# A change to a kernel

A Trainium2 kernel in raw Bass for eight cores. Each change is traced through the code before it is run; then its result is given, and at the end why.

## The inputs

From the reference program:

~~~python
kernel_name = 'mk_seq_preln_d1_jaxref_1024_ce47e1'
~~~

The reference program's inputs, by name, type and shape, before any split over the cores:

~~~text
L0_attn_x: float32 [16, 2048, 1024]
L0_attn_Wq: float32 [1024, 1024]
L0_attn_Wk: float32 [1024, 1024]
L0_attn_Wv: float32 [1024, 1024]
L0_attn_Wf1: float32 [1024, 128]
L0_attn_Wf2: float32 [128, 1024]
L0_attn_Wbeta: float32 [1024, 8]
L0_attn_Wog1: float32 [1024, 128]
L0_attn_Wog2: float32 [128, 1024]
L0_attn_norm_w: float32 [1024]
L0_attn_Wo: float32 [1024, 1024]
L0_ffn_w1: float32 [1024, 4096]
L0_ffn_b1: float32 [4096]
L0_ffn_w2: float32 [4096, 1024]
L0_ffn_b2: float32 [1024]
~~~

## The kernel

This version passes the check below. Parts that the changes do not touch are left out, as marked.

~~~python
import numpy as np
import ml_dtypes
from contextlib import ExitStack
import concourse.bass as bass
import concourse.mybir as mybir
from concourse.bass_utils import run_bass_kernel_spmd
F32 = mybir.dt.float32
BF16 = mybir.dt.bfloat16
AF = mybir.ActivationFunctionType
ALU = mybir.AluOpType
BF = ml_dtypes.bfloat16
AX = mybir.AxisListType.X
BATCH, NCORES, SEQ, D, H, HD = 16, 8, 2048, 1024, 8, 128
C, MACRO, FFN = 64, 256, 4096
# ... lines 15 to 20 left out
U = 32
# ... lines 22 to 26 left out
def build_program():
# ... lines 28 to 34 left out
    for nm, shp in (("w1", [D, FFN]), ("w2", [FFN, D])):
        wbf[nm] = nc.dram_tensor(f"wbf_{nm}", shp, BF16, kind="Internal")
# ... lines 37 to 56 left out
    with ExitStack() as ctx:
        def sb(cx, name, shape, dt=F32):
            return cx.enter_context(nc.sbuf_tensor(name, shape, dt))
        def sem(name):
            return ctx.enter_context(nc.semaphore(name))
        PS = [ctx.enter_context(nc.psum_tensor(f"PB{i}", [128, 512], F32)) for i in range(8)]
# ... lines 63 to 66 left out
        bank_full = [sem(f"bank_full{i}") for i in range(8)]
        bank_read = [sem(f"bank_read{i}") for i in range(8)]
        RING_D, RING_C = (0, 1, 2), (3, 4, 5, 6, 7)
        USE, fills, turns = {}, [0] * 8, {}
        def next_bank(ring, *key):
            turn = turns.get(ring, 0)
            turns[ring] = turn + 1
            b = ring[turn % len(ring)]
            fills[b] += 1
            USE[key] = (b, fills[b])
            return b, fills[b]
        def valid(m):
            return 0 <= m < NMA
        d_const, d_small, d_x = sem("d_const"), sem("d_small"), sem("d_x")
        d_wa, d_wb, d_nw = sem("d_wa"), sem("d_wb"), sem("d_nw")
        d_wq0, d_wk0, d_wv0 = sem("d_wq0"), sem("d_wk0"), sem("d_wv0")
        d_wqs, d_wks, d_wos = sem("d_wqs"), sem("d_wks"), sem("d_wos")
        d_stage = [sem("d_stage0"), sem("d_stage1")]
        d_wvs, d_ffn, d_vh = sem("d_wvs"), sem("d_ffn"), sem("d_vh")
# ... lines 86 to 98 stand in the diff
            Wf1 = sb(ca, "Wf1_bf", [128, 8 * HD], BF16)
            Wf2 = sb(ca, "Wf2_bf", [128, D], BF16)
# ... lines 101 to 105 left out
            rowpick = sb(ca, "rowpick", [128, 8], BF16)
            keep = sb(ca, "keep", [128, 8 * (C + 1)], BF16)
# ... lines 108 to 113 stand in the diff
            lncol = sb(ca, "lncol", [128, 32])
            q = sb(ca, "q", [128, 2048], BF16)
            k = sb(ca, "k", [128, 2048], BF16)
            v = [sb(ca, f"v{i}", [128, 2048], BF16) for i in range(2)]
            y = sb(ca, "y", [128, 2048], BF16)
            foh = [sb(ca, f"foh{i}", [128, 512], BF16) for i in range(2)]
            lam = sb(ca, "lam", [128, U * (C + 1)])
            NE = 2
            E = [sb(ca, f"E{i}", [128, 8 * (C + 1)]) for i in range(NE)]
            Bt = [sb(ca, f"Bt{i}", [128, U * 128], BF16) for i in range(2)]
            Kt = sb(ca, "Kt", [128, U * 128], BF16)
            qd = [sb(ca, f"qd{i}", [128, U * C], BF16) for i in range(2)]
            Mx = sb(ca, "Mx", [128, 2048])
            Aq = sb(ca, "Aq", [128, U * C], BF16)
            Ktm = sb(ca, "Ktm", [128, U * 128], BF16)
            TT = sb(ca, "TT", [128, U * 128], BF16)
# ... lines 130 to 137 left out
            R = sb(ca, "R", [128, 16 * 128], BF16)
            W = sb(ca, "W", [128, 16 * 128], BF16)
# ... lines 140 to 147 left out
            Mb = Mx[:].bitcast(BF16)
            xn = cNf[:].bitcast(BF16)
            cmpN, Lm = cTf[:].bitcast(BF16)[:, 0:1024], cTf[:].bitcast(BF16)[:, 1024:2048]
            po = W[:].bitcast(F32)
# ... lines 152 to 158 stand in the diff
            S3b = un(S0b[:], 128)
            def two_steps(t, lo, n):
                a = t[:]
                return bass.AP(a.tensor, a.offset + lo, [list(a.ap[0]), [C + 1, 8], [1, n], [1, 2]])
# ... lines 163 to 169 stand in the diff
                    for j in range(4):
                        u = 4 * i + j
                        t = e.matmul(PS[b][:, j * 128:(j + 1) * 128], Bt[n % 2][:, u * 128:(u + 1) * 128],
# ... lines 173 to 226 left out
            def pe_ss(e, d):
                b, n = next_bank(RING_D, "ss", d)
                e.wait_ge(bank_read[b], n - 1)
                e.wait_ge(a_sq, 4 * (d + 1))
                for s in range(2):
                    for h in range(8):
                        t = e.matmul(PS[b][:, s * 8 + h:s * 8 + h + 1],
                                     y[:, h * 256 + s * 128:h * 256 + (s + 1) * 128],
                                     onescol[:], start=True, stop=True)
                t.then_inc(bank_full[b], 1)
            def pe_fo(e, d):
                b, n = next_bank(RING_D, "fo", d)
                e.wait_ge(bank_read[b], n - 1)
                if d == 0:
                    e.wait_ge(d_small, 16 * 5)
                for i, Wt in enumerate((Wf1, Wog1)):
                    for kk in range(8):
                        t = e.matmul(PS[b][:, i * 256:(i + 1) * 256], Wt[:, kk * HD:(kk + 1) * HD],
                                     lnT[:, kk * MACRO:(kk + 1) * MACRO], start=(kk == 0), stop=(kk == 7))
                t.then_inc(bank_full[b], 1)
            def pe_v(e, d, i):
# ... lines 248 to 260 left out
            def pe_be(e, d):
                b, n = next_bank(RING_D, "be", d)
                e.wait_ge(bank_read[b], n - 1)
                for s in range(2):
                    for kk in range(8):
                        t = e.matmul(PS[b][:, s * 8:(s + 1) * 8],
                                     lnT[:, kk * MACRO + s * 128:kk * MACRO + (s + 1) * 128],
                                     Wbe[:, kk * H:(kk + 1) * H], start=(kk == 0), stop=(kk == 7))
                t.then_inc(bank_full[b], 1)
# ... lines 270 to 280 left out
            def pe_steps(e, d):
                b, n = next_bank(RING_D, "cs", d)
                e.wait_ge(bank_read[b], n - 1)
                e.wait_ge(v_c, 3 * (d + 1))
                for c in range(2):
                    t = e.matmul(PS[b][:, c * 16:(c + 1) * 16], tosteps[:, c * 128:(c + 1) * 128],
                                 ceb[:, 16:32], start=True, stop=True)
                t.then_inc(bank_full[b], 1)
            def pe_merge(e, m, nm, hp):
                b, n = next_bank(RING_C, nm, m, hp)
                e.wait_ge(bank_read[b], n - 1)
                if nm == "Z1":
# ... lines 293 to 299 stand in the diff
                    if hp == 0:
                        e.wait_ge(v_sp, 2 * m + 2)
                        e.wait_ge(a_sp, 2 * m + 1)
                elif nm == "Z2":
                    ub, un_ = USE["U1", m, hp]
                    e.wait_ge(bank_read[ub], un_)
                    if hp == 0:
                        e.wait_ge(a_sp, 2 * m + 2)
                else:
                    zb, zn = USE["Z2", m, hp]
                    e.wait_ge(bank_read[zb], zn)
                    e.wait_ge(v_t21, 4 * m + hp + 1)
                for i in range(8):
# ... lines 313 to 323 stand in the diff
                t.then_inc(bank_full[b], 1)
# ... lines 325 to 389 left out
            def pe_lt(e, m):
                e.wait_ge(v_xn, 2 * (m + 1))
                for g in range(2):
# ... lines 393 to 395 left out
                    for i in range(8):
                        kk, s = 4 * g + i // 2, i % 2
                        t = e.transpose(psb(b)[:, i * 128:(i + 1) * 128],
                                        xn[:, s * D + kk * 128:s * D + (kk + 1) * 128], IDB)
                    t.then_inc(bank_full[b], 1)
            def pe_rs(e, m):
                b, n = next_bank(RING_D, "rs", m)
                e.wait_ge(bank_read[b], n - 1)
                for h in range(8):
                    e.wait_ge(a_ysq, 4 * m + h // 2 + 1)
                    t = e.matmul(PS[b][:, 0:MACRO], rowsum[:, 127 - h:255 - h],
                                 R[:, h * MACRO:(h + 1) * MACRO], start=(h == 0), stop=(h == 7))
                t.then_inc(bank_full[b], 1)
            def pe_out(e, m):
                e.wait_ge(v_hl, 2 * (m + 1))
# ... lines 411 to 432 left out
            def pe_a(e):
# ... lines 434 to 436 left out
                for it in range(-2, NMA):
# ... lines 438 to 502 stand in the diff
                    for half in range(2):
                        c0 = s * D + half * 512
                        e.bn_stats(lncol[:, 12 * s + 6 * half:12 * s + 6 * half + 6],
# ... lines 506 to 525 left out
            def dve_M(e, n):
                sb_, sn = USE["cs", n]
                e.wait_ge(bank_read[sb_], sn)
                for i in range(8):
                    b, f = USE["M", n, i]
                    e.wait_ge(bank_full[b], f)
                    if n:
                        zb, zn = USE["Z2", n - 1, i // 2]
                        e.wait_ge(bank_full[zb], zn)
                    u = 4 * i
# ... lines 536 to 541 stand in the diff
                if n:
                    ob, on = USE["O", n - 1, 1, 1]
                    e.wait_ge(bank_full[ob], on)
# ... lines 545 to 598 left out
            def dve_scan(e, d, hp):
                sl = slice(hp * 8 * (C + 1), (hp + 1) * 8 * (C + 1))
                e.wait_ge(a_lam, 8 * d + 2 * hp + 2)
                e.tensor_tensor_scan(lam[:, sl], keep[:], lam[:, sl], 0.0, ALU.mult,
                                     ALU.add).then_inc(v_scan, 1)
            def dve_ss(e, d):
                b, n = USE["ss", d]
                e.wait_ge(bank_full[b], n)
                if d:
                    e.wait_ge(a_rv, 2 * d)
                    e.wait_ge(v_c, 3 * d)
                e.tensor_copy(ssc[:], PS[b][:, 0:16]).then_inc(bank_read[b], 1)
            def dve_c(e, d):
# ... lines 612 to 622 left out
                e.wait_ge(v_c, 3 * d + 2)
                e.tensor_scalar(ceb[:, 16:32], ceb[:, 16:32], -2.0, None, ALU.mult).then_inc(v_c, 1)
            def dve_steps(e, d):
                b, n = USE["cs", d]
                p = 32 * (d % 3)
# ... lines 628 to 635 stand in the diff
                    e.wait_ge(bank_full[b], n)
                    e.tensor_copy(TT3[0:32, us, 32:64], p3[0:32, :, 0:32])
                    e.tensor_copy(TT3[64:96, us, 96:128], p3[64:96, :, 32:64]).then_inc(bank_read[b], 1)
                    e.wait_ge(bank_read[b], n)
                    e.transpose(Tn3[32:64, us, 0:32], TT3[0:32, us, 32:64]).then_inc(v_t21, 1)
            def dve_R(e, m, c):
# ... lines 642 to 653 left out
            def dve_SO(e, m, c):
                for g in range(4):
# ... lines 656 to 659 left out
                    ss = S0f[:, g * 512:(g + 1) * 512]
                    e.tensor_tensor(ss, PS[b][:], ss, ALU.add).then_inc(bank_read[b], 1)
                    if g % 2:
                        half = g // 2
                        b, n = USE["O", m, c, half]
                        e.wait_ge(bank_full[b], n)
                        if c == 0 and half == 0:
                            gb, gn = USE["gt", m, 3]
                            e.wait_ge(bank_read[gb], gn)
                            if m:
                                ob, on = USE["wo", m - 1, 3]
                                e.wait_ge(bank_full[ob], on)
                            if valid(m + 2):
                                sb_, sn = USE["ss", m + 2]
                                e.wait_ge(bank_full[sb_], sn)
                        ya = y[:].rearrange("p (a c t) -> p a c t", c=2, t=C)[:, 8 * half:8 * half + 8, c, :]
                        ga = gate[:].rearrange("p (a c t) -> p a c t", c=2, t=C)[:, 8 * half:8 * half + 8, c, :]
                        e.scalar_tensor_tensor(ya, ga, 1.0, un(PS[b][:], C), ALU.add,
                                               ALU.mult).then_inc(bank_read[b], 1)
            def dve_hl(e, m):
                e.wait_ge(a_rms, 2 * (m + 1))
# ... lines 681 to 694 left out
            def dve_wo(e):
# ... lines 696 to 708 left out
                e.memset(TT[:], 0.0).then_inc(v_set, 1)
# ... lines 710 to 715 stand in the diff
                dve_norm(e, 0)
                dve_lt(e, 0)
                for it in range(-2, NMA):
                    m, n, d = it, it + 1, it + 2
# ... lines 720 to 769 stand in the diff
                        dve_wo(e)
            def act_ln(e, m):
                e.wait_ge(v_ln, 6 * (m + 1))
                e.activation(lncol[:, 28:30], lncol[:, 25:29:2], AF.Ln, bias=epsc[:, 0:1]).then_inc(a_ln, 1)
                e.wait_ge(a_ln, 2 * m + 1)
                if m:
                    e.wait_ge(v_xn, 2 * m)
                e.activation(lncol[:, 30:32], lncol[:, 28:30], AF.Exp, scale=-0.5).then_inc(a_ln, 1)
            def act_Kt(e, n, hp):
                b, f = USE["Kt", n, hp]
                e.wait_ge(bank_full[b], f)
                if n:
                    sb_, sn = USE["S", n - 1, 1, 3]
# ... lines 783 to 786 left out
            def act_gate(e, m):
                for hp in range(4):
                    b, n = USE["gt", m, hp]
                    e.wait_ge(bank_full[b], n)
                    if m:
                        ob, on = USE["O", m - 1, 1, hp // 2]
                        e.wait_ge(bank_read[ob], on)
                    e.activation(gate[:, hp * 512:(hp + 1) * 512], PS[b][:], AF.Tanh,
                                 scale=0.5).then_inc(bank_read[b], 1)
            def act_q(e, d, hp):
# ... lines 797 to 809 stand in the diff
                if d and hp == 0:
                    sb_, sn = USE["ss", d - 1]
                    e.wait_ge(bank_full[sb_], sn)
                    if d >= 3:
                        ob, on = USE["wo", d - 3, 3]
                        e.wait_ge(bank_full[ob], on)
                e.activation(y[:, hp * 512:(hp + 1) * 512], ks, AF.Square).then_inc(a_sq, 1)
            def act_fo(e, d):
                b, n = USE["fo", d]
                e.wait_ge(bank_full[b], n)
                if d >= 2:
                    gb, gn = USE["gt", d - 2, 3]
                    e.wait_ge(bank_full[gb], gn)
                e.copy(foh[d % 2][:], PS[b][:]).then_inc(bank_read[b], 1)
            def act_v(e, d):
                for i in range(4):
                    b, n = USE["v", d, i]
                    e.wait_ge(bank_full[b], n)
                    if d >= 2 and i == 0:
                        e.wait_ge(d_vh, 64 * (d - 1))
                    e.activation(v[d % 2][:, i * 512:(i + 1) * 512], PS[b][:], AF.Silu).then_inc(bank_read[b], 1)
            def act_be(e, d):
                b, n = USE["be", d]
                e.wait_ge(bank_full[b], n)
                if d:
                    e.wait_ge(v_c, 3 * d)
                e.activation(ceb[:, 0:16], PS[b][:, 0:16], AF.Exp, scale=-1.0).then_inc(bank_read[b], 1)
            def act_f2(e, d, hp):
                b, n = USE["f2", d, hp]
                e.wait_ge(bank_full[b], n)
                if d == 0 and hp == 0:
                    e.wait_ge(g_set, 1)
                l3 = lam3[:, 8 * hp:8 * hp + 8, 1:C + 1]
                e.activation(l3, un(PS[b][:], C), AF.Exp, scale=-1.0).then_inc(bank_read[b], 1)
                e.wait_ge(bank_read[b], n)
                e.activation(l3, l3, AF.Ln, bias=epsc[:, 3:4]).then_inc(a_lam, 2)
            def act_rv(e, d):
                p = 16 * (d % 2)
                b, n = USE["ss", d]
                e.wait_ge(bank_read[b], n)
                if d >= 2:
                    e.wait_ge(g_v, 2 * (d - 1))
# ... lines 852 to 864 stand in the diff
                e.wait_ge(v_scan, 4 * (d + 1))
                p = 32 * (d % 3)
                if d >= 3:
# ... lines 868 to 873 stand in the diff
                    if n:
                        b, f = USE["U2", n - 1, 3]
                        e.wait_ge(bank_full[b], f)
                    else:
                        e.wait_ge(g_set, 5)
                    dst, src, blocks = Tn3, cN3, (1, 2)
# ... lines 880 to 946 left out
            def act_out(e, m, i):
# ... lines 948 to 955 left out
                e.copy(po[:, (i % 2) * 512:(i % 2 + 1) * 512], PS[b][:]).then_inc(bank_read[b], 1)
            def act_a(e):
                e.wait_ge(v_set, 1)
                act_ln(e, 0)
                for it in range(-2, NMA):
# ... lines 961 to 1064 stand in the diff
                def dc(g):
                    return dcol[:, p + 8 * g + c:p + 8 * g + 8:2].unsqueeze(2).broadcast_to((128, 4, 128))
                for g in (1, 3):
                    b, n = USE["S", m, c, g]
                    e.wait_ge(bank_read[b], n)
                    ob, on = USE["O", m, c, g // 2]
# ... lines 1071 to 1073 left out
                for g in range(4):
                    if g % 2 == 0:
                        e.wait_ge(a_s0b, 2 * (2 * m + c) + g // 2 + 1)
                    else:
                        e.wait_ge(g_s0b, 2 * (2 * m + c) + g // 2 + 1)
                    s3 = S3[:, 4 * g:4 * g + 4, :]
                    e.tensor_tensor(s3, s3, dc(g), ALU.mult).then_inc(g_dec, 1)
# ... lines 1081 to 1086 stand in the diff
                        e.wait_ge(bank_read[b], n)
                    v3 = un(v[d % 2][:, s * D:(s + 1) * D], 128)
                    e.tensor_tensor(v3, v3, rv[:, p + 8 * s:p + 8 * s + 8].unsqueeze(2).broadcast_to((128, 8, 128)),
                                    ALU.mult).then_inc(g_v, 1)
            def pool_lane_init(e, n):
                if n:
                    e.wait_ge(v_tr, 2 * n)
# ... lines 1094 to 1109 stand in the diff
                                wh[nm].ap().rearrange("(k p) j -> p k j", p=128)
                                ).then_inc(d_wq0 if nm == "Wq" else d_wk0, 16)
# ... lines 1112 to 1125 left out
                for it in range(-2, NMA):
                    m, n, d = it, it + 1, it + 2
                    vm, vn, vd = valid(m), valid(n), valid(d)
                    if it in (2, 5):
                        nm = "w1" if it == 2 else "w2"
# ... lines 1131 to 1147 stand in the diff
                if m:
# ... lines 1149 to 1151 left out
            def sp_vh(e, n):
                e.wait_ge(g_v, 2 * (n + 1))
                if n:
                    b, f = USE["W", n - 1, 1, 3]
                    e.wait_ge(bank_full[b], f)
                else:
                    e.wait_ge(g_set, 5)
                for s in range(2):
                    for c in range(2):
                        e.dma_start(Vh[1::2, (2 * s + c) * 1024:(2 * s + c + 1) * 1024],
                                    v[n % 2][c * C:(c + 1) * C, s * D:(s + 1) * D]).then_inc(d_vh, 16)
            def sync_a(e):
                sp_x(e, 0)
                for dst, src in ((ident, c_ident), (mask, c_mask), (rowsum, c_rowsum),
                                 (rowpick, c_rowpick), (keep, c_keep), (tosteps, c_tosteps)):
                    e.dma_start(dst[:], src.ap()).then_inc(d_const, 16)
# ... lines 1168 to 1191 left out
                for it in range(-1, NMA):
                    m, n, d = it, it + 1, it + 2
                    vm, vn, vd = valid(m), valid(n), valid(d)
# ... lines 1195 to 1198 left out
                    if vm and vd:
                        b, f = USE["k", d, 3]
                        e.wait_ge(bank_full[b], f)
                        if it == 0:
                            e.wait_ge(d_wks, 16)
                            e.wait_ge(d_wos, 32)
                        e.dma_start(WB[:], wbf["Wo"].ap()).then_inc(d_wb, 16)
                    if valid(d + 1):
                        b, f = USE["v", d, 3]
                        e.wait_ge(bank_full[b], f)
                        e.dma_start(WA[:], wbf["Wq"].ap()).then_inc(d_wa, 16)
                    if vn:
                        sp_vh(e, n)
                    if valid(it + 4):
                        sp_x(e, it + 4)
                    if vm:
                        for i in range(4):
# ... lines 1216 to 1456 left out
~~~

## The check

Each version is built for the chip and then run in the instruction-level simulator with its race detector on. The run must end, and the outputs must be finite and agree with the reference within bounds. A version can fail by a data race, a semaphore race, a deadlock, NaN or inf, wrong values, a read of memory that it has not written, or a refusal by the build. The simulator fills memory that was never written with NaN and refuses most reads of bytes that still belong to an earlier tile.

## Change 1, to the kernel above

~~~diff
--- before.py
+++ after.py
@@ -86,13 +86,12 @@
         d_x2 = [sem("d_x2a"), sem("d_x2b")]
         a_ln, a_sq, a_lam, a_e, a_dc, a_rv = (sem(n) for n in (
             "a_ln", "a_sq", "a_lam", "a_e", "a_dc", "a_rv"))
-        a_s0b, a_ysq, a_rms, a_sp = (sem(n) for n in ("a_s0b", "a_ysq", "a_rms", "a_sp"))
+        a_s0b, a_ysq, a_rms, a_sp, a_z = (sem(n) for n in ("a_s0b", "a_ysq", "a_rms", "a_sp", "a_z"))
         v_set, v_wo, v_ln, v_xn, v_cmp, v_lm, v_el = (sem(n) for n in (
             "v_set", "v_wo", "v_ln", "v_xn", "v_cmp", "v_lm", "v_el"))
-        v_tr, v_sp, v_t21, v_scan, v_c, v_hl, v_ss = (sem(n) for n in (
-            "v_tr", "v_sp", "v_t21", "v_scan", "v_c", "v_hl", "v_ss"))
-        g_set, g_mul, g_dec, g_s0b, g_v, g_t, g_z = (sem(n) for n in (
-            "g_set", "g_mul", "g_dec", "g_s0b", "g_v", "g_t", "g_z"))
+        v_tr, v_sp, v_t21, v_scan, v_c, v_hl, v_ss, v_mul = (sem(n) for n in (
+            "v_tr", "v_sp", "v_t21", "v_scan", "v_c", "v_hl", "v_ss", "v_mul"))
+        g_set, g_dec, g_s0b, g_v, g_t = (sem(n) for n in ("g_set", "g_dec", "g_s0b", "g_v", "g_t"))
         with ExitStack() as ca:
             WA = sb(ca, "WA", [128, 8 * D], BF16)
             WB = sb(ca, "WB", [128, 8 * D], BF16)
@@ -108,6 +107,7 @@
             onescol = sb(ca, "onescol", [128, 1], BF16)
             nw = sb(ca, "nw", [128, 8])
             epsc = sb(ca, "epsc", [128, 4])
+            zcol = sb(ca, "zcol", [128, 1])
             xs = sb(ca, "xs", [128, 2 * D])
             cNf = sb(ca, "cNf", [128, 1024])
             lnT = sb(ca, "lnT", [128, 8 * MACRO], BF16)
@@ -152,7 +152,6 @@
             def un(t, w):
                 return t.rearrange("p (u w) -> p u w", w=w)
             M3, TT3, Tn3 = un(Mb, 128), un(TT[:], 128), un(Tn[:], 96)
-            TT4 = TT[:].rearrange("p (u b h c) -> p u b h c", b=2, h=2, c=32)
             cN3, cT3, cM3 = un(cNf[:], 32), un(cTf[:], 32), un(cmpN, 32)
             lam3 = un(lam[:], C + 1)
             S3 = un(S0f[:], 128)
@@ -163,7 +162,7 @@
             def pe_M(e, n):
                 for i in range(8):
                     hp = i // 2
-                    e.wait_ge(g_mul, 12 * n + 3 * hp + 3)
+                    e.wait_ge(v_mul, 12 * n + 3 * hp + 3)
                     b, f = next_bank(RING_C, "M", n, i)
                     if f > 1:
                         e.wait_ge(bank_read[b], f - 1)
@@ -293,7 +292,7 @@
                     if hp == 0:
                         e.wait_ge(v_sp, 2 * m + 1)
                         if m:
-                            e.wait_ge(g_z, 4 * m)
+                            e.wait_ge(a_z, 3 * m)
                 elif nm == "U1":
                     zb, zn = USE["Z1", m, hp]
                     e.wait_ge(bank_read[zb], zn)
@@ -313,11 +312,15 @@
                     u = 8 * hp + i
                     o = slice(i * 64, (i + 1) * 64)
                     if nm == "Z1":
-                        t = e.matmul(PS[b][:, o], Mb[:, u * 128:(u + 1) * 128], TT4[:, u, :, 1, :],
-                                     start=True, stop=True)
+                        for k2 in range(2):
+                            r = slice(64 * k2, 64 * k2 + 64)
+                            t = e.matmul(PS[b][:, i * 64 + 32 * k2:i * 64 + 32 * k2 + 32],
+                                         Mb[r, u * 128:(u + 1) * 128],
+                                         TT[r, u * 128 + 64 * k2 + 32:u * 128 + 64 * k2 + 64],
+                                         start=True, stop=True)
                     elif nm == "Z2":
-                        t = e.matmul(PS[b][:, o], Mb[:, u * 128:(u + 1) * 128],
-                                     TT[:, u * 128 + 64:(u + 1) * 128], start=True, stop=True)
+                        t = e.matmul(PS[b][:, o], Mb[64:128, u * 128:(u + 1) * 128],
+                                     TT[64:128, u * 128 + 64:(u + 1) * 128], start=True, stop=True)
                     else:
                         t = e.matmul(PS[b][0:96, o], Tn[:, u * 96:(u + 1) * 96],
                                      R[:, u * 64:(u + 1) * 64], start=True, stop=True)
@@ -438,65 +441,65 @@
                     m, n, d = it, it + 1, it + 2
                     vm, vn, vd = valid(m), valid(n), valid(d)
                     if vm:
-                        pe_gate(e, m)
-                    if vd:
-                        pe_qk(e, d, "q", 0)
-                        pe_qk(e, d, "q", 1)
-                    if vm:
                         for hp in range(4):
                             pe_merge(e, m, "Z1", hp)
-                    for half in range(2):
-                        if vd:
-                            pe_qk(e, d, "q", 2 + half)
-                        if vm:
-                            pe_merge(e, m, "U1", 2 * half)
-                            pe_merge(e, m, "U1", 2 * half + 1)
-                    for half in range(2):
-                        if vd:
-                            pe_qk(e, d, "k", half)
-                        if vm:
-                            pe_merge(e, m, "Z2", 2 * half)
-                            pe_merge(e, m, "Z2", 2 * half + 1)
-                    for half in range(2):
-                        if vd:
-                            pe_qk(e, d, "k", 2 + half)
-                        if vm:
-                            pe_merge(e, m, "U2", 2 * half)
-                            pe_merge(e, m, "U2", 2 * half + 1)
-                    if vd:
-                        pe_fo(e, d)
-                        pe_ss(e, d)
+                    if vd:
+                        pe_qk(e, d, "q", 0)
+                    if vm:
+                        for hp in range(4):
+                            pe_merge(e, m, "U1", hp)
+                    if vd:
+                        pe_qk(e, d, "q", 1)
+                    if vm:
+                        for hp in range(4):
+                            pe_merge(e, m, "Z2", hp)
+                    if vd:
+                        pe_qk(e, d, "q", 2)
+                    if vm:
+                        for hp in range(4):
+                            pe_merge(e, m, "U2", hp)
                     if vn:
                         pe_M(e, n)
-                    if vd:
-                        for i in range(4):
-                            pe_v(e, d, i)
-                        pe_be(e, d)
+                    if vm:
+                        pe_gate(e, m)
+                    if vd:
+                        pe_qk(e, d, "q", 3)
+                        pe_qk(e, d, "k", 0)
                     if vm:
                         pe_R(e, m, 0)
                     if vd:
-                        pe_f2(e, d, 0)
-                        pe_f2(e, d, 1)
+                        pe_qk(e, d, "k", 1)
                     if vm:
                         pe_W(e, m, 0)
                         pe_SO(e, m, 0)
                     if vd:
-                        pe_f2(e, d, 2)
-                        pe_f2(e, d, 3)
+                        pe_qk(e, d, "k", 2)
                     if vm:
                         pe_R(e, m, 1)
+                    if vd:
+                        pe_qk(e, d, "k", 3)
+                    if vm:
                         pe_W(e, m, 1)
                         pe_SO(e, m, 1)
                     if vn:
                         pe_Kt(e, n)
                     if vd:
-                        pe_steps(e, d)
+                        pe_ss(e, d)
+                        pe_fo(e, d)
                     if vm:
                         pe_rs(e, m)
+                    if vd:
+                        for i in range(4):
+                            pe_v(e, d, i)
+                        pe_be(e, d)
+                        for hp in range(4):
+                            pe_f2(e, d, hp)
                     if valid(it + 3):
                         pe_lt(e, it + 3)
                     if vm:
                         pe_out(e, m)
+                    if vd:
+                        pe_steps(e, d)
             def dve_stats(e, m):
                 e.wait_ge(d_x, 16 * (m + 1))
                 for s in range(2):
@@ -536,6 +539,35 @@
                     p = 32 * (n % 3)
                     cb = cc[:, p + u:p + u + 4].unsqueeze(2).broadcast_to((128, 4, 128))
                     e.tensor_tensor(M3[:, u:u + 4, :], un(PS[b][:], 128), cb, ALU.mult).then_inc(bank_read[b], 1)
+            def mul_done(j):
+                return 12 * (j // 8) + 3 * (j % 8 // 2) + 2 + j % 2
+            def dve_mul(e, n, hp):
+                us = slice(hp * 1024, (hp + 1) * 1024)
+                ks = k[:, hp * 512:(hp + 1) * 512].rearrange("p (u t) -> p u t", t=C)
+                k2 = ks.unsqueeze(3).broadcast_to((128, 8, C, 2))
+                j = 8 * n + 2 * hp
+                Em, Ep = E[j % NE], E[(j + 1) % NE]
+                b, f = USE["k", n, hp]
+                e.wait_ge(bank_read[b], f)
+                b, f = USE["q", n, hp]
+                e.wait_ge(bank_read[b], f)
+                if n >= 2:
+                    b, f = USE["R", n - 2, 1, hp]
+                    e.wait_ge(bank_full[b], f)
+                    b, f = USE["O", n - 2, 1, hp // 2]
+                    e.wait_ge(bank_full[b], f)
+                if n:
+                    b, f = USE["Aq", n - 1, hp]
+                    e.wait_ge(bank_full[b], f)
+                e.wait_ge(a_e, j + 1)
+                e.tensor_tensor(Bt[n % 2][:, us].rearrange("p (u t s) -> p u t s", t=C, s=2), k2,
+                                two_steps(Em, 0, C), ALU.mult).then_inc(v_mul, 1)
+                e.tensor_tensor(un(qd[n % 2][:, hp * 512:(hp + 1) * 512], C),
+                                un(q[:, hp * 512:(hp + 1) * 512], C),
+                                un(Em[:], C + 1)[:, :, 1:C + 1], ALU.mult).then_inc(v_mul, 1)
+                e.wait_ge(a_e, j + 2)
+                e.tensor_tensor(Kt[:, us].rearrange("p (u t s) -> p u t s", t=C, s=2), k2,
+                                two_steps(Ep, 0, C), ALU.mult).then_inc(v_mul, 1)
             def dve_Aq(e, n, hp):
                 b, f = USE["Aq", n, hp]
                 e.wait_ge(bank_full[b], f)
@@ -628,8 +660,8 @@
                 e.wait_ge(bank_full[b], n)
                 e.tensor_copy(cc[:, p:p + 32].rearrange("p (h s c) -> p c s h", h=8, s=2),
                               PS[b][:, 0:32].rearrange("p (c s h) -> p c s h", c=2, s=2)).then_inc(bank_read[b], 1)
-            def dve_merge(e, m):
-                for hp in range(4):
+            def dve_merge(e, m, half):
+                for hp in (2 * half, 2 * half + 1):
                     us = slice(8 * hp, 8 * hp + 8)
                     b, n = USE["U1", m, hp]
                     p3 = un(PS[b][:], 64)
@@ -710,6 +742,7 @@
             def dve_a(e):
                 for i, val in enumerate((EPS_LN, EPS_K, EPS_RMS, 1.0)):
                     t = e.memset(epsc[:, i:i + 1], val)
+                e.memset(zcol[:], 0.0)
                 t.then_inc(v_set, 1)
                 e.memset(onescol[:], 1.0).then_inc(v_set, 1)
                 dve_stats(e, 0)
@@ -720,50 +753,56 @@
                     vm, vn, vd, vl = valid(m), valid(n), valid(d), valid(it + 3)
                     if vl:
                         dve_stats(e, it + 3)
-                    if vm:
-                        dve_merge(e, m)
-                    if vd:
-                        dve_ss(e, d)
                     if vn:
+                        dve_mul(e, n, 0)
+                    if vm:
+                        dve_merge(e, m, 0)
+                    if vn:
+                        dve_mul(e, n, 1)
+                    if vm:
+                        dve_merge(e, m, 1)
+                    if vn:
+                        dve_mul(e, n, 2)
+                        dve_mul(e, n, 3)
                         dve_M(e, n)
                         dve_compact(e, n)
                     if vm:
-                        dve_R(e, m, 0)
-                    if vm:
-                        dve_SO(e, m, 0)
-                    if vm:
-                        dve_R(e, m, 1)
-                    if vd:
-                        dve_scan(e, d, 0)
-                        dve_scan(e, d, 1)
-                    if vm:
-                        dve_SO(e, m, 1)
-                    if vd:
-                        dve_scan(e, d, 2)
-                        dve_scan(e, d, 3)
-                        dve_c(e, d)
+                        for c in range(2):
+                            dve_R(e, m, c)
+                            dve_SO(e, m, c)
                     if vn:
                         for hp in range(4):
                             dve_Aq(e, n, hp)
-                        elim(e, n, 0, 11)
-                    if vd:
-                        dve_steps(e, d)
+                    if vd:
+                        dve_ss(e, d)
+                    if vn:
+                        elim(e, n, 0, 10)
+                    if vm:
+                        dve_hl(e, m)
                     if vl:
                         dve_norm(e, it + 3)
                     if vn:
-                        elim(e, n, 11, 15)
-                    if vm:
-                        dve_hl(e, m)
+                        elim(e, n, 10, 14)
                     if vl:
                         dve_lt(e, it + 3)
-                    if vn:
-                        elim(e, n, 15, 17)
                     for half in range(2):
                         if vm:
                             dve_bc(e, m, 2 * half)
                             dve_bc(e, m, 2 * half + 1)
                         if vn:
-                            elim(e, n, 17 + 7 * half, 24 + 7 * half)
+                            elim(e, n, 14 + 4 * half, 18 + 4 * half)
+                    for half in range(2):
+                        if vd:
+                            dve_scan(e, d, 2 * half)
+                            dve_scan(e, d, 2 * half + 1)
+                        if vn and half == 0:
+                            elim(e, n, 22, 26)
+                    if vd:
+                        dve_c(e, d)
+                    if vn:
+                        elim(e, n, 26, 31)
+                    if vd:
+                        dve_steps(e, d)
                     if vn:
                         dve_lanes_out(e, n)
                     if it == -2:
@@ -797,13 +836,13 @@
                 b, n = USE["q", d, hp]
                 e.wait_ge(bank_full[b], n)
                 if d:
-                    e.wait_ge(g_mul, 12 * (d - 1) + 3 * hp + 2)
+                    e.wait_ge(v_mul, 12 * (d - 1) + 3 * hp + 2)
                 e.activation(q[:, hp * 512:(hp + 1) * 512], PS[b][:], AF.Silu).then_inc(bank_read[b], 1)
             def act_k(e, d, hp):
                 b, n = USE["k", d, hp]
                 e.wait_ge(bank_full[b], n)
                 if d:
-                    e.wait_ge(g_mul, 12 * (d - 1) + 3 * hp + 3)
+                    e.wait_ge(v_mul, 12 * (d - 1) + 3 * hp + 3)
                 ks = k[:, hp * 512:(hp + 1) * 512]
                 e.activation(ks, PS[b][:], AF.Silu).then_inc(bank_read[b], 1)
                 e.wait_ge(bank_read[b], n)
@@ -852,13 +891,11 @@
                 e.activation(rv[:, p:p + 16], ssc[:], AF.Ln, bias=epsc[:, 1:2]).then_inc(a_rv, 1)
                 e.wait_ge(a_rv, 2 * d + 1)
                 e.activation(rv[:, p:p + 16], rv[:, p:p + 16], AF.Exp, scale=-0.5).then_inc(a_rv, 1)
-            def mul_done(j):
-                return 12 * (j // 8) + 3 * (j % 8 // 2) + 2 + j % 2
             def act_e(e, d, idx):
                 hp, j = idx // 2, 8 * d + idx
                 e.wait_ge(v_scan, 4 * d + hp + 1)
                 if j >= NE:
-                    e.wait_ge(g_mul, mul_done(j - NE))
+                    e.wait_ge(v_mul, mul_done(j - NE))
                 e.activation(E[j % NE][:], lam[:, hp * 520:(hp + 1) * 520], AF.Exp,
                              scale=1.0 if idx % 2 else -1.0).then_inc(a_e, 1)
             def act_dc(e, d):
@@ -868,6 +905,15 @@
                     e.wait_ge(g_dec, 8 * (d - 2))
                 e.activation(dcol[:, p:p + 32].unsqueeze(2), lam3[:, :, C:C + 1], AF.Exp,
                              scale=-1.0).then_inc(a_dc, 1)
+            def act_clear(e, m):
+                b, n = USE["U2", m, 3]
+                e.wait_ge(bank_full[b], n)
+                b, n = USE["W", m, 1, 3]
+                e.wait_ge(bank_full[b], n)
+                z3 = zcol[:].unsqueeze(2)
+                e.copy(Tn3[32:64, :, 0:32], z3[32:64].broadcast_to((32, U, 32))).then_inc(a_z, 1)
+                e.copy(TT3[0:32, :, 32:64], z3[0:32].broadcast_to((32, U, 32))).then_inc(a_z, 1)
+                e.copy(TT3[64:96, :, 96:128], z3[64:96].broadcast_to((32, U, 32))).then_inc(a_z, 1)
             def act_spread_T(e, n, which):
                 if which == "n":
                     e.wait_ge(v_tr, 2 * n + 2)
@@ -961,104 +1007,67 @@
                     m, n, d = it, it + 1, it + 2
                     vm, vn, vd = valid(m), valid(n), valid(d)
                     if vm:
-                        act_gate(e, m)
-                    if vd:
-                        act_q(e, d, 0)
-                        act_q(e, d, 1)
-                    if vm:
                         act_spread_T(e, m, "n")
+                    if vn:
+                        act_e(e, n, 0)
+                        act_e(e, n, 1)
+                    if vm:
                         for hp in range(4):
                             act_merge(e, m, "Z1", hp)
                         act_spread_T(e, m, "t")
-                    if vd:
-                        act_q(e, d, 2)
+                    if vn:
+                        for idx in range(2, 6):
+                            act_e(e, n, idx)
+                    if vm:
+                        for hp in range(4):
+                            act_merge(e, m, "Z2", hp)
+                    if vn:
+                        act_e(e, n, 6)
+                        act_e(e, n, 7)
+                        act_dc(e, n)
+                    if vm:
+                        for hp in range(4):
+                            act_merge(e, m, "U2", hp)
+                    if vd:
+                        for hp in range(3):
+                            act_q(e, d, hp)
+                    if vm:
+                        act_gate(e, m)
+                    if vd:
                         act_q(e, d, 3)
-                    for half in range(2):
+                        act_k(e, d, 0)
+                    for c in range(2):
+                        if vd and c == 0:
+                            act_k(e, d, 1)
+                        if vm:
+                            for g in range(4):
+                                act_W(e, m, c, g)
+                            act_S(e, m, c, 0)
+                            act_S(e, m, c, 2)
                         if vd:
-                            act_k(e, d, half)
-                        if vm:
-                            act_merge(e, m, "Z2", 2 * half)
-                            act_merge(e, m, "Z2", 2 * half + 1)
-                    for half in range(2):
-                        if vd:
-                            act_k(e, d, 2 + half)
-                        if vm:
-                            act_merge(e, m, "U2", 2 * half)
-                            act_merge(e, m, "U2", 2 * half + 1)
-                    if vd:
-                        act_fo(e, d)
-                        act_v(e, d)
-                        act_be(e, d)
-                        act_f2(e, d, 0)
-                    if vm:
-                        for g in range(4):
-                            act_W(e, m, 0, g)
-                    if vd:
-                        act_f2(e, d, 1)
-                    if vm:
-                        act_S(e, m, 0, 0)
-                        act_S(e, m, 0, 2)
-                    if vd:
-                        act_f2(e, d, 2)
-                        act_f2(e, d, 3)
-                        act_rv(e, d)
-                    if vm:
-                        for g in range(4):
-                            act_W(e, m, 1, g)
-                        act_S(e, m, 1, 0)
-                        act_S(e, m, 1, 2)
-                    if vd:
-                        act_e(e, d, 0)
-                        act_e(e, d, 1)
-                    if valid(it + 3):
-                        act_ln(e, it + 3)
+                            act_k(e, d, 2 + c)
                     for hp in range(4):
                         if vn:
                             act_Kt(e, n, hp)
                         if vm:
                             act_ysq(e, m, hp)
                     if vd:
-                        act_dc(e, d)
+                        act_fo(e, d)
+                        act_v(e, d)
+                    if valid(it + 3):
+                        act_ln(e, it + 3)
                     if vm:
                         act_rms(e, m)
-                    for i in range(4):
-                        if vd:
-                            act_e(e, d, 2 + i)
-                    for i in range(4):
-                        if vm:
+                    if vd:
+                        act_be(e, d)
+                        for hp in range(4):
+                            act_f2(e, d, hp)
+                        act_rv(e, d)
+                    if vm:
+                        if valid(m + 1):
+                            act_clear(e, m)
+                        for i in range(4):
                             act_out(e, m, i)
-                        if vd and i % 2:
-                            act_e(e, d, 6 + i // 2)
-            def pool_mul(e, d, idx):
-                hp, j = idx // 2, 8 * d + idx
-                ks = k[:, hp * 512:(hp + 1) * 512].rearrange("p (u t) -> p u t", t=C)
-                k2 = ks.unsqueeze(3).broadcast_to((128, 8, C, 2))
-                us = slice(hp * 1024, (hp + 1) * 1024)
-                e.wait_ge(a_e, j + 1)
-                Ex = E[j % NE]
-                if idx % 2:
-                    if d:
-                        b, w = USE["Aq", d - 1, hp]
-                        e.wait_ge(bank_full[b], w)
-                    dst = Kt
-                else:
-                    b, w = USE["k", d, hp]
-                    e.wait_ge(bank_read[b], w)
-                    if d >= 2:
-                        b, w = USE["R", d - 2, 1, hp]
-                        e.wait_ge(bank_full[b], w)
-                    dst = Bt[d % 2]
-                d4 = dst[:, us].rearrange("p (u t s) -> p u t s", t=C, s=2)
-                e.tensor_tensor(d4, k2, two_steps(Ex, 0, C), ALU.mult).then_inc(g_mul, 1)
-                if idx % 2 == 0:
-                    b, w = USE["q", d, hp]
-                    e.wait_ge(bank_read[b], w)
-                    if d >= 2:
-                        b, w = USE["O", d - 2, 1, hp // 2]
-                        e.wait_ge(bank_full[b], w)
-                    e.tensor_tensor(un(qd[d % 2][:, hp * 512:(hp + 1) * 512], C),
-                                    un(q[:, hp * 512:(hp + 1) * 512], C),
-                                    un(Ex[:], C + 1)[:, :, 1:C + 1], ALU.mult).then_inc(g_mul, 1)
             def pool_state(e, m, c):
                 p = 32 * (m % 3)
                 e.wait_ge(a_dc, m + 1)
@@ -1081,6 +1090,8 @@
             def pool_v(e, d):
                 p = 16 * (d % 2)
                 e.wait_ge(a_rv, 2 * d + 2)
+                b, n = USE["M", d, 0]
+                e.wait_ge(bank_full[b], n)
                 for s in range(2):
                     for j in range(2):
                         b, n = USE["v", d, 2 * s + j]
@@ -1094,16 +1105,6 @@
                 e.memset(Tl[:], 0.0).then_inc(g_t, 1)
                 e.wait_ge(g_t, 2 * n + 1)
                 e.memset(Tl[:, 0:1024:33], 1.0).then_inc(g_t, 1)
-            def pool_clear(e, m):
-                b, n = USE["U2", m, 3]
-                e.wait_ge(bank_full[b], n)
-                b, n = USE["W", m, 1, 3]
-                e.wait_ge(bank_full[b], n)
-                e.wait_ge(g_dec, 8 * (m + 1))
-                blocks = (Tn3[32:64, :, 0:32], TT3[0:32, :, 32:64], TT3[64:96, :, 96:128], TT3[0:64, :, 64:128])
-                for i, blk_ in enumerate(blocks):
-                    e.memset(blk_, 0.0).then_inc(g_z, 1)
-                    e.wait_ge(g_z, 4 * m + i + 1)
             def pool_a(e):
                 for dst, nm in ((WA, "Wq"), (WB, "Wk")):
                     e.dma_start(dst[:].rearrange("p (k j) -> p k j", k=8),
@@ -1131,17 +1132,10 @@
                         e.dma_start(wbf[nm].ap(), wh[nm].ap()).then_inc(d_ffn, 16)
                     if vn:
                         pool_lane_init(e, n)
-                    if vm:
-                        pool_state(e, m, 0)
-                    if vd:
-                        pool_v(e, d)
-                    if vm:
-                        pool_state(e, m, 1)
-                        if valid(m + 1):
-                            pool_clear(e, m)
-                    if vd:
-                        for idx in range(8):
-                            pool_mul(e, d, idx)
+                        pool_v(e, n)
+                    if vm:
+                        for c in range(2):
+                            pool_state(e, m, c)
             def tok_rows(h, m, s):
                 return h.ap()[s, m * TOK:(m + 1) * TOK, :]
             def sp_x(e, m):
~~~

### Trace

1. The hunks in diff order.
 - Semaphores: `a_z` and `v_mul` are added; `g_mul` and `g_z` are removed.
 - A new SBUF tensor `zcol` [128, 1] fp32 is added; `TT4` is dropped.
 - `pe_M` waits on `v_mul`; Z1 waits on `a_z`, 3*m.
 - Z1 becomes two K=64 matmuls per u; Z2 becomes one K=64 matmul on partitions 64 to 127.
 - The `pe_a` order changes: Z1/U1/Z2/U2 and M first, `pe_qk` spread out, `pe_ss` and `pe_fo` after `pe_SO(e, m, 1)`.
 - `dve_mul` is new; `mul_done` moves up; `dve_merge` takes a half.
 - `dve_a` sets `zcol`, and its loop is reordered.
 - `act_q`, `act_k` and `act_e` wait on `v_mul`; `act_clear` is new; the ACT loop is reordered, with `act_e`/`act_dc` one iteration later.
 - `pool_mul` and `pool_clear` go; `pool_v` gains a wait on M and moves to n.

2. Do the `v_mul` counts match? `dve_mul(n, hp)` increments three times, in the order Bt, qd, Kt. After hp of n the count is 12n+3hp+3, which is what `pe_M` asks. For n=1, hp=0, j=8: Bt and qd bring it to 14, Kt to 15. `mul_done(8)` = 12+0+2+0 = 14 and `mul_done(9)` = 15. `act_e` with j=10 writes E[0] after 14, so both readers of E[0] are finished. `act_q` asks +2 and `act_k` +3, which cover the last readers of q and k. The counts agree.

3. Can DVE and ACT block each other over E? For it=0, n=1, ACT issues idx 0 and 1 before its Z1 copies. DVE `dve_mul(1,0)` needs `a_e` 9 and 10, then `dve_merge(0, half 0)` needs U1 0 and 1. U1 needs the Z1 reads, which ACT issues next, after idx 1. Idx 4 (j=12) needs `mul_done(10)` = 17, from `dve_mul(1,1)`, which follows merge half 0. Idx 6 needs `mul_done(12)` = 20, from `dve_mul(1,2)`, after merge half 1, which needs only U1. No cycle here.

4. The scan of d then waits `a_lam` 8d+2hp+2. This holds.

5. Is `zcol` written before it is read? `t.then_inc(v_set, 1)` hangs on the last epsc memset, ahead of the `zcol` memset, so `v_set` at 1 does not cover it. The following `onescol` memset increments later on the same FIFO engine. `act_clear(0)` comes at the end of it=0, after ACT has waited for many later DVE results, such as `bank_read` of S. The bytes are there by then.

6. Are the cleared blocks enough? Z1 with k2=0 reads TT[0:64, 32:64] and with k2=1 TT[64:128, 96:128]. `act_clear` zeroes rows 0:32 of the first and 64:96 of the second. Z2 reads only rows 64:128 of columns 64:128, so the uncleared block TT[0:64, 64:128] is no longer read by either. `a_z` rises by three per m and Z1 asks 3*m. The arithmetic closes.

7. Z1's row tiles: `Mb[r, ...]` alternates between partitions 0 and 64, with both outputs in bank b on all 128 partitions and nothing between. The Trainium skill's PSUM page states that two TensorE writes from different row tiles into one bank × quadrant, in flight together, can raise a collision. This is a real hazard on silicon; whether the simulator's detector models it is not shown. It stays open as a possible B.

8. The move of `pe_ss`: who waits for it? `dve_SO` is untouched. For c == 0 and half == 0 it holds `if valid(m + 2): sb_, sn = USE["ss", m + 2]` and `e.wait_ge(bank_full[sb_], sn)`. The reason is y: `act_k` still writes the squares of k for d into y, `pe_ss` reads them, and `dve_SO` then overwrites y. At it=0, m=0 and d=2, so `dve_SO(0, 0)` waits for ss of 2.

9. Where does that wait sit? In `dve_SO` the loop goes g=0, g=1, then at g=1 the half-0 part with the ss wait. Before it DVE has read S(0,0,0) and S(0,0,1). S(0,0,2), S(0,0,3), O(0,0,0) and O(0,0,1) are still unread, and `dve_R(0, 1)` and `dve_SO(0, 1)` come later in DVE's queue.

10. Can PE reach `pe_ss(2)`? In the new order PE issues `pe_SO(m, 0)`, k 2, `pe_R(m, 1)`, k 3, `pe_W(m, 1)`, `pe_SO(m, 1)`, `pe_Kt`, and only then `pe_ss`. `pe_SO(0, 1)` must fill four S banks and two O banks, which only `dve_SO(0, 1)` reads. With the four unread ones that makes ten fills, and there are eight banks, of which a ring holds three or five. The bodies of `pe_R`, `pe_W` and `pe_SO` are left out, but `bank_read` exists to hold such refills back, so PE stops before `pe_ss`.

11. Is there a second path to the same stop? `pe_ss(2)` waits `a_sq` 12, thus all four `act_k(2, hp)`. ACT now issues `act_k(2, 2)` after `act_S(0, 0, 2)`, and `act_k(2, 3)` after all of `act_W(0, 1, g)` and `act_S(0, 1, ...)`. `act_S(0, 1, 0)` copies a state that only `dve_SO(0, 1)` produces; its waits are left out, but the W banks for c=1 also depend on PE work behind `dve_R(0, 1)`. So ACT waits for DVE, DVE for PE, and PE for ACT.

12. Did the earlier order avoid it? There `pe_ss` stood before `pe_M` and `pe_R(m, 0)`, and all four `act_k` stood before `act_W(m, 0, g)`, so the ss wait was met without any S or O bank. The new order closes the loop, while y remains a single [128, 2048] tensor.

13. Remaining places: `pool_v(n)` waits `a_rv` 2n+2 and M(n, 0), both met before the stop, and `sp_vh` follows `g_v`. At it=-2 and it=-1 vm is false, so `dve_SO` does not run and both trips finish. The added SBUF is 4 bytes per partition.

14. Weighing: the cycle DVE (ss wait inside `dve_SO(0, 0)`) → PE (`pe_ss` behind `pe_SO(0, 1)`) → banks and squares held behind DVE exists on every schedule at it=0. The row-tile overlap in Z1 is met slightly earlier, but is only possible and may not be checked. The forecast is a deadlock in the first trip with m=0.

Verdict before the run: it deadlocks (chance of passing: 4 in 100).

### Result

The version failed with a data race.

~~~text
PsumBankConflict: PSUM bank conflict (core 0): PE WRITE(PB4) and the earlier PE WRITE(PB4) both use PSUM bank 4, partitions 0-31, and nothing orders them: the earlier instruction is PE instruction #581 and engine PE is only synchronized with PE instructions through #580. PSUM collision: two Tensor Engine matmuls from different row tiles (stationary operands at SBUF partitions 0 and 64, tiling mode 64x128) write the same PSUM bank quadrant (partitions 0-127 and 0-127) without ordering. The PE array runs different row tiles of one tiling mode concurrently; on trn2 this is NRT error 1004 (PSUM_COLLISION) at 4 or more fp32 columns per matmul and silently wrong sums at 1-2 columns.
Prior Instruction I-712 :  PE Matmult out=[dt.float32@PB4_set:[[512, 128], [1, 32]]] in=[dt.bfloat16@TT_set+32:[[4096, 64], [1, 32]], dt.bfloat16@Mx_set:[[4096, 64], [1, 128]]] start_tensor_calc=True stop_tensor_calc=True tile_size=(64, 128) tile_position=(0, 0) 
Current Instruction I-713 :  PE Matmult out=[dt.float32@PB4_set+32:[[512, 128], [1, 32]]] in=[dt.bfloat16@TT_set+262240:[[4096, 64], [1, 32]], dt.bfloat16@Mx_set+262144:[[4096, 64], [1, 128]]] start_tensor_calc=True stop_tensor_calc=True tile_size=(64, 128) tile_position=(64, 0) 
~~~

## Trying a fix

Step 7: I-712 and I-713 are Z1's `k2` pair, tile positions (0, 0) and (64, 0), both writing PB4. One PE wait per bank must separate the row groups. The cycle of steps 8 to 12 comes next; keys and `pe_ss` must precede `pe_R`, as moving only squares needs space.

~~~diff
--- before.py
+++ after.py
@@ -93,4 +93,5 @@
             "v_tr", "v_sp", "v_t21", "v_scan", "v_c", "v_hl", "v_ss", "v_mul"))
         g_set, g_dec, g_s0b, g_v, g_t = (sem(n) for n in ("g_set", "g_dec", "g_s0b", "g_v", "g_t"))
+        p_z = sem("p_z")
         with ExitStack() as ca:
             WA = sb(ca, "WA", [128, 8 * D], BF16)
@@ -309,14 +310,17 @@
                     e.wait_ge(bank_read[zb], zn)
                     e.wait_ge(v_t21, 4 * m + hp + 1)
-                for i in range(8):
+                for step in range(16 if nm == "Z1" else 8):
+                    k2, i = divmod(step, 8)
                     u = 8 * hp + i
                     o = slice(i * 64, (i + 1) * 64)
                     if nm == "Z1":
-                        for k2 in range(2):
-                            r = slice(64 * k2, 64 * k2 + 64)
-                            t = e.matmul(PS[b][:, i * 64 + 32 * k2:i * 64 + 32 * k2 + 32],
-                                         Mb[r, u * 128:(u + 1) * 128],
-                                         TT[r, u * 128 + 64 * k2 + 32:u * 128 + 64 * k2 + 64],
-                                         start=True, stop=True)
+                        r = slice(64 * k2, 64 * k2 + 64)
+                        t = e.matmul(PS[b][:, i * 64 + 32 * k2:i * 64 + 32 * k2 + 32],
+                                     Mb[r, u * 128:(u + 1) * 128],
+                                     TT[r, u * 128 + 64 * k2 + 32:u * 128 + 64 * k2 + 64],
+                                     start=True, stop=True)
+                        if step == 7:
+                            t.then_inc(p_z, 1)
+                            e.wait_ge(p_z, 4 * m + hp + 1)
                     elif nm == "Z2":
                         t = e.matmul(PS[b][:, o], Mb[64:128, u * 128:(u + 1) * 128],
@@ -465,19 +469,12 @@
                     if vd:
                         pe_qk(e, d, "q", 3)
-                        pe_qk(e, d, "k", 0)
+                        for hp in range(4):
+                            pe_qk(e, d, "k", hp)
+                        pe_ss(e, d)
                     if vm:
                         pe_R(e, m, 0)
-                    if vd:
-                        pe_qk(e, d, "k", 1)
-                    if vm:
                         pe_W(e, m, 0)
                         pe_SO(e, m, 0)
-                    if vd:
-                        pe_qk(e, d, "k", 2)
-                    if vm:
                         pe_R(e, m, 1)
-                    if vd:
-                        pe_qk(e, d, "k", 3)
-                    if vm:
                         pe_W(e, m, 1)
                         pe_SO(e, m, 1)
@@ -485,5 +482,4 @@
                         pe_Kt(e, n)
                     if vd:
-                        pe_ss(e, d)
                         pe_fo(e, d)
                     if vm:
@@ -767,4 +763,6 @@
                         dve_M(e, n)
                         dve_compact(e, n)
+                    if vd:
+                        dve_ss(e, d)
                     if vm:
                         for c in range(2):
@@ -774,7 +772,4 @@
                         for hp in range(4):
                             dve_Aq(e, n, hp)
-                    if vd:
-                        dve_ss(e, d)
-                    if vn:
                         elim(e, n, 0, 10)
                     if vm:
@@ -1036,8 +1031,7 @@
                     if vd:
                         act_q(e, d, 3)
-                        act_k(e, d, 0)
+                        for hp in range(4):
+                            act_k(e, d, hp)
                     for c in range(2):
-                        if vd and c == 0:
-                            act_k(e, d, 1)
                         if vm:
                             for g in range(4):
@@ -1045,6 +1039,4 @@
                             act_S(e, m, c, 0)
                             act_S(e, m, c, 2)
-                        if vd:
-                            act_k(e, d, 2 + c)
                     for hp in range(4):
                         if vn:
~~~

`p_z` reaches 4m+hp+1 when the lower-row group of that bank completes, so no (64, 0) write can overlap it. The keys and `pe_ss` now need nothing from `dve_R` or `dve_SO`, and `dve_ss` frees its bank early. The open risk is another stop: `pe_rs` takes a ring D bank before `pe_v`, while `act_v` precedes `act_rms`. If the left-out bodies put v in ring D and read rs in `act_rms`, v cannot finish. That weighs heavily. Chance of passing: 42 in 100.

The patched version deadlocked.

~~~text
DeadlockException: Deadlock detected!
simulate(): machine quiescent with 5 timeline(s) still parked — deadlock:
  Core 0: ACT waits for PE, PE waits for ACT.
  Core 0: ACT is stuck at I-21238 (EventSemaphore, just before kernel.py:864): bank_full0 (Sem100) is 21 and must be >= 22. PE I-1528 (Matmult, kernel.py:257) would add 1, but comes 8 instructions after I-1520, where PE is stuck; 165 more instructions would add to it.
  Core 0: PE is stuck at I-1520 (EventSemaphore, just before kernel.py:257): bank_read0 (Sem108) is 20 and must be >= 21. ACT I-21239 (Activation, kernel.py:864) would add 1, but comes 1 instruction after I-21238, where ACT is stuck; 166 more instructions would add to it.
[cut]
~~~

### A second try, on top of the first

The row-tile conflict is gone, and the patch fell short on a stop that the first fault had hidden. Ring D takes 2 fills in the first `pe_lt` and 22 in each of the first two trips: 46. Trip it=0 adds q 0 to 2, four gates, q 3, four k, ss and fo: 60. So rs is fill 61, bank 0 use 21, and v 2 is fill 64, use 22. `pe_v` waits for `bank_read0` 21, rs's read; `act_v` waits for `bank_full0` 22. That read likely stands in the left-out `act_rms`, which the ACT order leaves behind all of `act_v`. With PE's fill order and the ring kept, a repair must drain rs before v 2. ACT calls `act_rms` ahead of `act_v`; this keeps both PE's fill order and the ring.

~~~diff
--- before.py
+++ after.py
@@ -1046,9 +1046,10 @@
                     if vd:
                         act_fo(e, d)
+                    if vm:
+                        act_rms(e, m)
+                    if vd:
                         act_v(e, d)
                     if valid(it + 3):
                         act_ln(e, it + 3)
-                    if vm:
-                        act_rms(e, m)
                     if vd:
                         act_be(e, d)
~~~

PE fills fo and rs without any v bank, and `act_ysq` already precedes them, so `act_rms` can finish and free bank 0 for v 2. Then be, f2, lt and wo follow in ring order, with readers that do not wait for later fills. The run has only reached it=0, so a race or stop in the new tail, where `dve_bc`, `act_clear` and `act_out` meet left-out waits, may still be hidden. The exact bank count supports the repair more than that risk weakens it. Chance of passing: 66 in 100.

The patched version passed the check.

The pass confirms the `p_z` wait, which cures the row-tile race and keeps the K=64 halves, and the `act_rms` move; the patched version was not run on a chip. The interleaving of k with `pe_R`, `pe_W` and `pe_SO` is given up.

"keys and `pe_ss` must precede `pe_R`" is too strong: the ss wait stands in `dve_SO`, at c=0. That move and `dve_ss`'s were not tested alone. The fill counts also guess left-out rings. `zcol`'s memset still follows the one that raises `v_set`.

## Why change 1 failed

The deciding rule stands in the message and on the Trainium skill's PSUM page: different row tiles of one tiling mode may not write one bank × quadrant at the same time, and software must order them. Before the change, one K=128 matmul per u read `TT4[:, u, :, 1, :]`, so Z1 had no row tiles to order.

The same page measures error 1004 on trn2 at 4 or more fp32 columns per matmul; these have 32, so that error is to be expected on a chip.

The second fault has its own rule: where PE fills a ring in turn, an engine may not wait for a later fill before it frees the bank that this fill needs. Before the change `pe_rs` came after `pe_v` on PE, as `act_rms` came after `act_v` on ACT. The change moved `pe_rs` ahead and left `act_rms`, the likely reader of rs, behind `act_v`.

The trace in hindsight. Step 7 found the pair and the skill's rule, then left it open, saying that whether the detector models it "is not shown". Step 14 called it "only possible". The check counts a data race as a failure, and the skill gives the threshold of 4 columns against 32 here. The loop issues `k2` 0 and 1 back to back with no wait, so nothing in the code ordered them. Z1 also stands at the head of the `vm` body, before `dve_SO(0, 0)` is reached, so the ranking was wrong.

The deadlock of steps 8 to 12 was never run, because the race stopped the first run and the first try already moved k and `pe_ss`. It is likely real: the wait `sb_, sn = USE["ss", m + 2]` stood in the failing code, with `pe_ss` behind `pe_SO(e, m, 1)`. The deadlock that did show was a different one, over rs and v. Step 13 lists the remaining places without comparing the order of `pe_rs` and `pe_v` on PE with that of `act_rms` and `act_v` on ACT. The patched version passes with the ss wait kept.

To carry over. When a full-height matmul is split into row tiles, such as K=64 halves at SBUF partitions 0 and 64, check whether two of them write the same PSUM bank × quadrant with no ordering; program order on the PE does not order different row tiles of one tiling mode. When fills of a shared ring are reordered, check that their readers free the banks in an order that the new fills allow.
